# Interleaving the expert-weight split (fp16 high and bf16 low parts) with attention and router work on ACT and DVE, and releasing the MoE phase on an earlier index signal

A Trainium2 kernel in raw Bass, reviewed for correctness before it was run.

## The reference

~~~python
import numpy as np
import jax
import jax.numpy as jnp
def _softmax(x, axis=-1):
    return jax.nn.softmax(x, axis=axis)
def _gelu(x):
    return jax.nn.gelu(x, approximate=True)
def _silu(x):
    return jax.nn.silu(x)
def _sigmoid(x):
    return jax.nn.sigmoid(x)
def _layernorm(x, axis=-1, eps=1e-05):
    m = jnp.mean(x, axis=axis, keepdims=True)
    v = jnp.var(x, axis=axis, keepdims=True)
    return (x - m) / jnp.sqrt(v + eps)
def _scatter_add(tgt, idx, src, axis=0):
    return tgt.at[idx].add(src)
def _segment_sum(src, seg, n):
    return jax.ops.segment_sum(src, seg, n)
kernel_name = 'mk_flamingo_gated_d1_seqx_r8_6d6b5d'
def setup_inputs(seed: int=0):
    np.random.seed(seed)
    _w = jnp.asarray
    def _rec_inputs():
        import jax
        import jax.numpy as jnp
        _rk = jax.random.key(seed)
        x = 7.22e-05 + 1 * jax.random.normal(jax.random.fold_in(_rk, 1), (4, 256, 256), jnp.float32)
        _lenS = 256 - jax.random.randint(jax.random.fold_in(_rk, 7), (4,), 0, max(1, 256 // 4) + 1, jnp.int32)
        _lenS2 = 256 - jax.random.randint(jax.random.fold_in(_rk, 8), (4,), 0, max(1, 256 // 4) + 1, jnp.int32)
        _ctx_1024P = jax.random.normal(jax.random.fold_in(_rk, 11), (4, 16, 128), jnp.float32)
        _ctx_1024c = jax.random.dirichlet(jax.random.fold_in(_rk, 511), 0.3 * jnp.ones((16,), jnp.float32), (4, 256))
        _ctx_1024t = jnp.einsum('bsk,bkd->bsd', _ctx_1024c, _ctx_1024P)
        _ctx_1024t = _ctx_1024t * jax.lax.rsqrt(jnp.mean(jnp.square(_ctx_1024t)) + 1e-12) * 0.953939
        ctx_1024 = 2.81802e-05 + 1.00001 * (_ctx_1024t + 0.3 * jax.random.normal(jax.random.fold_in(_rk, 611), (4, 256, 128), jnp.float32))
        _g = jax.random.normal(jax.random.fold_in(_rk, 9001), (2, 1), jnp.float32)
        _g = jnp.sign(_g) * jnp.maximum(jnp.abs(_g), 1.0) + (_g == 0) * 1.0
        g_xattn = _g[0]
        g_ffn = _g[1]
        return (x, ctx_1024, g_xattn, g_ffn)
    x, ctx_1024, g_xattn, g_ffn = _rec_inputs()
    def _L0_xattn_setup():
        import jax, jax.numpy as jnp
        import numpy as np
        key = jax.random.key(seed)
        ks = jax.random.split(key, 6)
        B, L, N, C, D = (8, 64, 256, 128, 128)
        return {'teacher_logits': jax.random.normal(ks[0], (B, L, N), dtype=jnp.float32), 'teacher_features': jax.random.normal(ks[1], (B, N, C), dtype=jnp.float32), 'Wq': jax.random.normal(ks[2], (D, C), dtype=jnp.float32) * (1.0 / np.sqrt(C)), 'bq': jnp.zeros((D,), dtype=jnp.float32), 'Wk': jax.random.normal(ks[3], (D, C), dtype=jnp.float32) * (1.0 / np.sqrt(C)), 'bk': jnp.zeros((D,), dtype=jnp.float32)}
    _L0_xattn_all = _L0_xattn_setup()
    _L0_xattn_in = {k: v for k, v in _L0_xattn_all.items() if k in ('Wq', 'bq', 'Wk', 'bk')}
    del _L0_xattn_all
    def _L0_ffn_setup():
        import jax, jax.numpy as jnp
        import numpy as np
        TOP_K = 2
        def _gelu(v):
            return jax.nn.gelu(v, approximate=False)
        key = jax.random.key(seed)
        ks = jax.random.split(key, 7)
        B, T, D, I, E = (2, 256, 256, 1024, 8)
        s = 0.02
        return {'x': jax.random.normal(ks[0], (B, T, D), jnp.float32), 'rw1': jax.random.normal(ks[1], (D, D // 2), jnp.float32) * s, 'rw2': jax.random.normal(ks[2], (D // 2, E), jnp.float32) * s, 'w1': jax.random.normal(ks[3], (E, D, I), jnp.float32) * s, 'b1': jax.random.normal(ks[4], (E, I), jnp.float32) * s, 'w2': jax.random.normal(ks[5], (E, I, D), jnp.float32) * s, 'b2': jax.random.normal(ks[6], (E, D), jnp.float32) * s}
    _L0_ffn_all = _L0_ffn_setup()
    _L0_ffn_in = {k: v for k, v in _L0_ffn_all.items() if k in ('rw1', 'rw2', 'w1', 'b1', 'w2', 'b2')}
    del _L0_ffn_all
    return {'x': x, 'ctx_1024': ctx_1024, 'g_xattn': g_xattn, 'g_ffn': g_ffn, 'L0_xattn_Wq': _L0_xattn_in['Wq'], 'L0_xattn_bq': _L0_xattn_in['bq'], 'L0_xattn_Wk': _L0_xattn_in['Wk'], 'L0_xattn_bk': _L0_xattn_in['bk'], 'L0_ffn_rw1': _L0_ffn_in['rw1'], 'L0_ffn_rw2': _L0_ffn_in['rw2'], 'L0_ffn_w1': _L0_ffn_in['w1'], 'L0_ffn_b1': _L0_ffn_in['b1'], 'L0_ffn_w2': _L0_ffn_in['w2'], 'L0_ffn_b2': _L0_ffn_in['b2']}
def reference(x, ctx_1024, g_xattn, g_ffn, L0_xattn_Wq, L0_xattn_bq, L0_xattn_Wk, L0_xattn_bk, L0_ffn_rw1, L0_ffn_rw2, L0_ffn_w1, L0_ffn_b1, L0_ffn_w2, L0_ffn_b2):
    import jax
    import jax.numpy as jnp
    def _L0_xattn_ref(teacher_logits, teacher_features, Wq, bq, Wk, bk):
        import jax, jax.numpy as jnp
        import numpy as np
        query = jnp.einsum('bnc,dc->bnd', teacher_features, Wq) + bq
        key = jnp.einsum('bnc,dc->bnd', teacher_features, Wk) + bk
        energy = jnp.einsum('bnd,bmd->bnm', query, key)
        attention = jax.nn.softmax(energy, axis=-1)
        x_m = jnp.einsum('bln,bmn->blm', teacher_logits, attention)
        return x_m
    def _L0_ffn_ref(x, rw1, rw2, w1, b1, w2, b2):
        import jax, jax.numpy as jnp
        import numpy as np
        TOP_K = 2
        def _gelu(v):
            return jax.nn.gelu(v, approximate=False)
        logits = _gelu(x @ rw1) @ rw2
        probs = jax.nn.softmax(logits, axis=-1)
        wgt, idx = jax.lax.top_k(probs, TOP_K)
        E = w1.shape[0]
        out = jnp.zeros_like(x)
        for e in range(E):
            Ye = _gelu(x @ w1[e] + b1[e]) @ w2[e] + b2[e]
            Ce = _gelu(b1[e]) @ w2[e] + b2[e]
            for k in range(TOP_K):
                mask = idx[..., k] == e
                active = jnp.any(mask).astype(x.dtype)
                term = jnp.where(mask[..., None], Ye, Ce)
                out = out + active * wgt[..., k:k + 1] * term
        return out
    x = x + jnp.tanh(g_xattn[0]) * _L0_xattn_ref(_layernorm(x, axis=-1), ctx_1024, L0_xattn_Wq, L0_xattn_bq, L0_xattn_Wk, L0_xattn_bk)
    x = x + jnp.tanh(g_ffn[0]) * _L0_ffn_ref(_layernorm(x, axis=-1), L0_ffn_rw1, L0_ffn_rw2, L0_ffn_w1, L0_ffn_b1, L0_ffn_w2, L0_ffn_b2)
    return x
_drawn_inputs = setup_inputs
def setup_inputs(seed=0):
    import zlib
    import numpy as np
    out = dict(_drawn_inputs(seed))
    spreads = {'L0_xattn_bq': (0.0, 0.1), 'L0_xattn_bk': (0.0, 0.8)}
    factors = {'L0_ffn_rw1': 4.026,
     'L0_ffn_rw2': 4.023,
     'L0_ffn_w1': 3.576,
     'L0_ffn_b1': 8.0,
     'L0_ffn_w2': 3.378,
     'L0_ffn_b2': 4.822}
    for name, (base, spread) in spreads.items():
        noise = np.random.default_rng([zlib.crc32(name.encode()), seed]).standard_normal(out[name].shape)
        drawn = base * np.exp(spread * noise) if base else spread * noise
        out[name] = jnp.asarray(drawn.astype(out[name].dtype))
    for name, factor in factors.items():
        out[name] = (out[name] * factor).astype(out[name].dtype)
    return out
~~~

## The kernel before

This version passed the check below.

Parts that the change does not touch are left out, as marked.

~~~python
import concourse.bass as bass
from concourse import mybir
from contextlib import ExitStack
P = 128
B, L, D = 4, 256, 256
C = 128
TOK = B * L
T = TOK // P
N_EXP, HID, TOPK = 8, 1024, 2
DC = D // P
HC = HID // P
RH = 128
EPS = 1e-5
BLOCKS = (TOPK * TOK + N_EXP + N_EXP * (P - 1)) // P
ROWS_X = 1 + TOK + N_EXP
ZERO_TOKEN = 1 + TOK
SECOND = 2 * TOK
ROWS_Y = SECOND + TOK + 1
SKIP = 8 * TOK
QPE = 4
QUARTERS = QPE * N_EXP
QW = D * HID // P // 2
RING = 6
BIG = 1e30
C_ID, C_UP, C_IOTA = 0, P, 2 * P
C_DESC = 3 * P
C_LT = C_DESC + N_EXP
C_THR = C_LT + N_EXP * N_EXP
C_BLK = C_THR + N_EXP
C_TOK = C_BLK + BLOCKS
C_DUM = C_TOK + T
C_ALL = C_DUM + 1
def flamingo_moe_kernel(nc, x, ctx_in, g_x, g_f, Wq, bq, Wk, bk, rw1, rw2, w1, b1, w2, b2, consts, out):
    F32, F16, BF16, I32 = mybir.dt.float32, mybir.dt.float16, mybir.dt.bfloat16, mybir.dt.int32
    ALU = mybir.AluOpType
    ACT = mybir.ActivationFunctionType
    X = mybir.AxisListType.X
    ctx = ExitStack()
    with ctx:
        def sb(name, shape, dt):
            return ctx.enter_context(nc.sbuf_tensor(name, shape, dt))
        def sem(name):
            return ctx.enter_context(nc.semaphore(name))
        x_table = nc.dram_tensor("x_table", [ROWS_X, 2 * D], F16, kind="Internal").ap()
        y_table = nc.dram_tensor("y_table", [ROWS_Y, D], F32, kind="Internal").ap()
        w_hi = sb("w_hi", [P, QUARTERS, QW], F16)
        w_lo = sb("w_lo", [P, QUARTERS, QW], BF16)
        w1_hi, w1_lo = [w[:, :, :].rearrange("p (e q) n -> p e q n", q=QPE) for w in (w_hi, w_lo)]
        w2_hi, w2_lo = [w[:, :, :].rearrange("p (e j q) (c n) -> p e j (q c) n", j=2, q=2, n=D) for w in (w_hi, w_lo)]
        stage = sb("stage", [P, RING, QW], F32)
        w1_words = [w[:, :, :].bitcast(mybir.dt.int32).rearrange("p (e q) n -> p e (q n)", q=QPE) for w in (w_hi, w_lo)]
        w1f = stage[:, 0:4, :].rearrange("p (u h) n -> p u h n", u=2)
        w1f_hi = [w1f[:, u, 0, :].bitcast(F16).rearrange("p (d n) -> p d n", d=DC) for u in range(2)]
# ... lines 54 to 77 left out
        bqk = sb("bqk", [P, 2], F32)
        gate = sb("gate", [P, 2], F32)
        tg = sb("tg", [P, 2], F32)
        bns = sb("bns", [P, T, 6], F32)
        mv = sb("mv", [P, T, 2], F32)
# ... lines 83 to 94 left out
        TE = T * N_EXP
# ... lines 96 to 119 left out
        r_f = sb("r_f", [P, TOPK * T], F32)
        scol = sb("scol", [P, 1], F32)
        dumb = sb("dumb", [P, BLOCKS], F16)
        oh = lnT[:, :, :, :].rearrange("p a b n -> p (a b n)").bitcast(F16)
        ohb = oh[:, 0:TOPK * T * BLOCKS].rearrange("p (k n) -> p k n", n=BLOCKS)
        ohc = oh[:, TOPK * T * BLOCKS:2 * TOPK * T * BLOCKS].rearrange("p (k n) -> p k n", n=BLOCKS)
        ohr = prob[:, :, :, :].rearrange("p a b n -> p (a b n)").bitcast(F16).rearrange(
            "p (k n) -> p k n", n=P)
        ebf = sb("ebf", [P, BLOCKS], F32)
        eb = sb("eb", [P, BLOCKS], I32)
        gidx = sb("gidx", [P, BLOCKS], I32)
        yidx = sb("yidx", [P, BLOCKS], I32)
        yt1 = sb("yt1", [P, BLOCKS], F32)
        yt2 = sb("yt2", [P, BLOCKS], F32)
        gcol = sb("gcol", [P, 2], I32)
        ycol = sb("ycol", [P, 2], I32)
        held = sb("held", [P, 1], F32)
        z = sb("z", [P, T], F32)
        wk = sb("wk", [P, TOPK, T], F32)
        act_f = sb("act_f", [P, TOPK, N_EXP], F32)
        cat = sb("cat", [P, T, 2 * N_EXP], F32)
        catT = kT[0:2 * N_EXP, :]
        xg = probT[:, :, :, :].rearrange("p a b n -> p (a b n)").bitcast(F16).rearrange(
            "p (u n) -> p u n", u=4)
        xT = cfT[:, 0:2 * D].bitcast(F16).rearrange("p (u n) -> p u n", u=2)
        lnx_flat = lnx[:, :, :].rearrange("p t n -> p (t n)")
        hidden = [lnx_flat[:, 0:HID], lnx_flat[:, HID:2 * HID]]
        h_hi = cf[:, :, :].rearrange("p t n -> p (t n)").bitcast(F16).rearrange(
            "p (u c n) -> p u c n", u=2, c=HC)
        h_lo = lnT[:, :, :, :].rearrange("p a b n -> p (a b n)").bitcast(BF16).rearrange(
            "p (u c n) -> p u c n", u=2, c=HC)
        ysb = qT[:, 2 * L:4 * L].rearrange("p (u n) -> p u n", u=2)
        zrow = lnT[0:N_EXP, 0, 0, :].bitcast(F16)
        bank = [ctx.enter_context(nc.psum_tensor(f"bank{i}", [P, 512], F32)) for i in range(8)]
        ident = cst[:, C_ID:C_ID + P]
# ... lines 155 to 159 left out
        dcode = cst[:, C_DUM:C_DUM + 1]
        in_cst, in_ctx, in_wqk, in_x, in_gate = [sem(n) for n in ("in_cst", "in_ctx", "in_wqk", "in_x", "in_gate")]
        in_router, in_bias = sem("in_router"), sem("in_bias")
        in_w = [sem(f"in_w{r}") for r in range(RING)]
# ... lines 164 to 166 left out
        var_ready, std_ready, ln_ready = sem("var_ready"), sem("std_ready"), sem("ln_ready")
        tg_ready = sem("tg_ready")
        tr_w, tr_ctx = sem("tr_w"), sem("tr_ctx")
        wT_ready, ctxT_a, ctxT_v = sem("wT_ready"), sem("ctxT_a"), sem("ctxT_v")
# ... lines 171 to 175 left out
        split_ready, table_sent = sem("split_ready"), [sem("table_sent0"), sem("table_sent1")]
        choice_ready, counted, onehot_ready, codes_done, index_ready = [
            sem(n) for n in ("choice_ready", "counted", "onehot_ready", "codes_done", "index_ready")]
        dlg_ready, elg_ready, cat_ready = sem("dlg_ready"), sem("elg_ready"), sem("cat_ready")
        w1_fetched = sem("w1_fetched")
# ... lines 181 to 187 left out
        def by_dve(q):
            return q % QPE == QPE - 1
        def low_done(q):
            mine = [k for k in range(q + 1) if by_dve(k) == by_dve(q)]
            return (lo_dve if by_dve(q) else lo_pool), len(mine)
        JN = BLOCKS // 2
        block = ctx.enter_context(nc.Block())
        @block.sync
        def _(sp):
# ... lines 197 to 202 left out
            sp.dma_start(cb[N_EXP:2 * N_EXP, :], b2).then_inc(in_bias, 16)
            for q in range(QUARTERS):
                if q >= RING:
                    sp.wait_ge(hi_ready, q - RING + 1)
                    sp.wait_ge(*low_done(q - RING))
                e, half = q // QPE, q % 2
                if q % QPE < 2:
                    src = w1[e, P * half:P * half + P, :]
                    dst = stage[:, q % RING, :]
                else:
                    src = w2[e, HID // 2 * half:HID // 2 * (half + 1), :].rearrange("(c p) n -> p c n", p=P)
                    dst = stage[:, q % RING, :].rearrange("p (c n) -> p c n", n=D)
# ... lines 215 to 231 left out
        def _(pool):
            for q in range(QUARTERS):
                if not by_dve(q):
                    pool.wait_ge(hi_ready, q + 1)
                    nc.gpsimd.tensor_tensor(out=w_lo[:, q, :], in0=stage[:, q % RING, :], in1=w_hi[:, q, :],
                                            op=ALU.subtract).then_inc(lo_pool, 1)
            wait = pool.wait_ge
            def hold():
                nc.gpsimd.tensor_tensor(out=held[:, :], in0=cst[:, 0:1], in1=cst[:, 0:1], op=ALU.add)
            def gather(j, u):
                nc.gpsimd.tensor_copy(gcol[:, u:u + 1], gidx[:, bass.ds(2 * j + u, 1)]).then_inc(gcol_ready, 1)
                wait(gcol_ready, 2 * j + u + 1)
                hold()
                nc.gpsimd.indirect_dma_start(
                    out=xg[:, u, :], out_offset=None, in_=x_table,
                    in_offset=bass.IndirectOffsetOnAxis(ap=gcol[:, u:u + 1], axis=0)).then_inc(gathered[u], 16)
            def scatter(j, u):
                wait(y_ready, 2 * j + u + 1)
                nc.gpsimd.tensor_copy(ycol[:, u:u + 1], yidx[:, bass.ds(2 * j + u, 1)]).then_inc(ycol_ready, 1)
                wait(ycol_ready, 2 * j + u + 1)
                hold()
                nc.gpsimd.indirect_dma_start(
                    out=y_table, out_offset=bass.IndirectOffsetOnAxis(ap=ycol[:, u:u + 1], axis=0),
                    in_=ysb[:, u, :], in_offset=None, bounds_check=ROWS_Y - 1,
                    oob_is_err=False).then_inc(scattered[u], 16)
            pool.wait_ge(index_ready, 2)
            pool.wait_ge(in_cst, 16)
            pool.wait_ge(zero_sent, 32)
            for u in range(2):
                pool.wait_ge(table_sent[u], 32)
            for u in range(2):
                gather(0, u)
            def pair(j, first=False, last=False):
                if not last:
                    for u in range(2):
                        wait(tr_x, 2 * j + u + 1)
                        wait(gathered[u], 16 * (j + 1))
                        gather(j + 1, u)
                if not first:
                    if not isinstance(j, int) or j > 1:
                        wait(scattered[1], 16 * (j - 1))
                    scatter(j - 1, 1)
                    wait(scattered[0], 16 * j)
                scatter(j, 0)
            pair(0, first=True)
            pair(1)
            with pool.Fori(2, JN - 1) as j:
                pair(j)
            pair(JN - 1, last=True)
            wait(scattered[1], 16 * (JN - 1))
            scatter(JN - 1, 1)
        @block.scalar
        def _(act):
            act.dma_start(wqk[:, 0, :], Wq).then_inc(in_wqk, 16)
            act.dma_start(wqk[:, 1, :], Wk).then_inc(in_wqk, 16)
            act.dma_start(bqk[:, 0:1], bq.rearrange("(p a) -> p a", a=1)).then_inc(in_wqk, 16)
            act.dma_start(bqk[:, 1:2], bk.rearrange("(p a) -> p a", a=1)).then_inc(in_wqk, 16)
            act.dma_start(gate[:, 0:1], g_x.rearrange("(o a) -> o a", a=1).broadcast_to([P, 1])).then_inc(in_gate, 16)
            act.dma_start(gate[:, 1:2], g_f.rearrange("(o a) -> o a", a=1).broadcast_to([P, 1])).then_inc(in_gate, 16)
            def high(a, b):
                for q in range(a, b):
                    act.wait_ge(in_w[q % RING], 16 * (q // RING + 1))
                    nc.scalar.activation(w_hi[:, q, :], stage[:, q % RING, :], ACT.Copy).then_inc(hi_ready, 1)
            def stds(n):
                act.wait_ge(var_ready, n)
                nc.scalar.activation(rstd[:, :], rstd[:, :], ACT.Sqrt).then_inc(std_ready, 1)
            act.wait_ge(zero_ready, 1)
            act.dma_start(x_table[0:1, :], zrow[0:1, :]).then_inc(zero_sent, 16)
            act.dma_start(x_table[ZERO_TOKEN:ROWS_X, :], zrow).then_inc(zero_sent, 16)
            stds(1)
            act.wait_ge(in_gate, 32)
            nc.scalar.activation(tg[:, :], gate[:, :], ACT.Tanh).then_inc(tg_ready, 1)
            act.wait_ge(tr_ctx, 2)
            nc.scalar.activation(cfT[:, 512:1024], bank[2][:, :], ACT.Copy).then_inc(ctxT_a, 1)
            for h in range(2):
                act.wait_ge(q_done, h + 1)
                nc.scalar.activation(qT[:, 512 * h:512 * h + 512], bank[3 + h][:, :], ACT.Identity,
                                     bias=bqk[:, 0:1]).then_inc(q_ready, 1)
            high(0, 4)
            e_bank = [1, 2, 0, 7]
            def exps(b):
                act.wait_ge(max_ready, b + 1)
                if b >= 2:
                    act.wait_ge(tr_p, b - 1)
                for j in range(2):
                    nc.scalar.activation(prob[:, b % 2, j, :], bank[e_bank[b]][:, L * j:L * j + L], ACT.Exp,
                                         bias=nmax[:, 2 * b + j:2 * b + j + 1],
                                         accum_out=rsum[:, 2 * b + j:2 * b + j + 1]).then_inc(exp_ready, 1)
            def probT_copy(b):
                act.wait_ge(tr_p, b + 1)
                if b >= 2:
                    act.wait_ge(mixed, b - 1)
                nc.scalar.activation(probT[:, b % 2, :, :], bank[e_bank[b]][:, :].rearrange("p (c n) -> p c n", c=2),
                                     ACT.Copy).then_inc(probT_ready, 1)
            exps(0)
            exps(1)
            probT_copy(0)
            exps(2)
            probT_copy(1)
            exps(3)
            high(4, 6)
            probT_copy(2)
            high(6, 7)
            probT_copy(3)
            high(7, 9)
            stds(2)
            for b in range(B):
                act.wait_ge(tr_xn, b + 1)
                if b >= 2:
                    act.wait_ge(rh_done, b - 1)
                nc.scalar.activation(xnT[:, b % 2, :, :], bank[e_bank[b]][:, :].rearrange("p (c n) -> p c n", c=2),
                                     ACT.Copy).then_inc(xnT_ready, 1)
                act.wait_ge(rh_done, b + 1)
                if b >= 2:
                    act.wait_ge(logits, b - 1)
                nc.scalar.activation(rh[:, b % 2, :], bank[3 + b][:, 0:L], ACT.Gelu).then_inc(rh_ready, 1)
            for b in range(B):
                act.wait_ge(split_ready, b + 1)
                act.dma_start(x_table[1 + L * b:1 + L * b + L, :].rearrange("(j p) n -> p j n", p=P),
                              split[b][:, :, :]).then_inc(table_sent[b % 2], 16)
            act.wait_ge(dlg_ready, 1)
            nc.scalar.activation(elg[:, :, :], dlg[:, :, :], ACT.Exp).then_inc(elg_ready, 1)
            high(9, QUARTERS)
            act.wait_ge(index_ready, 2)
            def gelus(j, u):
                i = 2 * j + u
                e = act.value_load(eb[0:1, bass.ds(i, 1)], min_val=0, max_val=N_EXP - 1)
                if not isinstance(j, int) or j:
                    act.wait_ge(h_ready, 4 * i - 4)
                for half in range(2):
                    act.wait_ge(h_done, 2 * i + half + 1)
                    for c in range(4):
                        cc = 4 * half + c
                        last = nc.scalar.activation(hidden[u][:, cc * P:cc * P + P],
                                                    bank[(0 if u == 0 else 6) + half][:, c * P:c * P + P],
                                                    ACT.Gelu, bias=b1T[:, bass.ds(e * HC + cc, 1)])
                    last.then_inc(gelu_done, 1)
            for u in range(2):
                gelus(0, u)
            with act.Fori(1, JN) as j:
                for u in range(2):
                    gelus(j, u)
        @block.vector
        def _(dve):
            steps = [0]
            def step(ins):
                steps[0] += 1
                ins.then_inc(v_step, 1)
                dve.wait_ge(v_step, steps[0])
            def low(q):
                dve.wait_ge(hi_ready, q + 1)
                nc.vector.tensor_tensor(out=w_lo[:, q, :], in0=stage[:, q % RING, :], in1=w_hi[:, q, :],
# ... lines 384 to 392 left out
                step(last)
                nc.vector.tensor_scalar(rstd[:, :], mv[:, :, 1], EPS, None, ALU.add).then_inc(var_ready, 1)
            def normalise(n, ready):
                dve.wait_ge(std_ready, n)
                step(nc.vector.reciprocal(rstd[:, :], rstd[:, :]))
                for t in range(T):
                    nc.vector.tensor_scalar(lnx[:, t, :], xs[:, t, :], mv[:, t, 0:1], rstd[:, t:t + 1],
                                            ALU.subtract, ALU.mult).then_inc(ready, 1)
            nc.vector.memset(zrow, 0.0).then_inc(zero_ready, 1)
            dve.wait_ge(in_x, 16)
            variances(stats(0, T))
            dve.wait_ge(tr_w, 1)
            nc.vector.tensor_copy(wqkT[:, :, :], bank[0][:, 0:2 * C].rearrange("p (a n) -> p a n", a=2)).then_inc(wT_ready, 1)
            dve.wait_ge(tr_ctx, 1)
            nc.vector.tensor_copy(cfT[:, 0:512], bank[1][:, :]).then_inc(ctxT_v, 1)
            nc.vector.tensor_copy(b1T[:, :], bank[0][:, 2 * C:2 * C + HC * N_EXP]).then_inc(wT_ready, 1)
            for h in range(2):
                dve.wait_ge(k_done, h + 1)
                nc.vector.tensor_scalar(kT[:, 512 * h:512 * h + 512], bank[5 + h][:, :], bqk[:, 1:2], None,
                                        ALU.add).then_inc(k_ready, 1)
            normalise(1, ln_ready)
            e_bank = [1, 2, 0, 7]
            def maxima(b):
                dve.wait_ge(energy, b + 1)
                nc.vector.tensor_reduce(out=nmax[:, 2 * b:2 * b + 2],
                                        in_=bank[e_bank[b]][:, :].rearrange("p (j n) -> p j n", j=2),
                                        axis=X, op=ALU.max, negate=True).then_inc(max_ready, 1)
            def probs(b):
                dve.wait_ge(exp_ready, 2 * b + 2)
                step(nc.vector.reciprocal(rinv[:, 2 * b:2 * b + 2], rsum[:, 2 * b:2 * b + 2]))
                for j in range(2):
                    last = nc.vector.tensor_scalar(prob[:, b % 2, j, :], prob[:, b % 2, j, :],
                                                   rinv[:, 2 * b + j:2 * b + j + 1], None, ALU.mult)
                last.then_inc(prob_ready, 1)
            def lnT_copy(b):
# ... lines 428 to 432 left out
            def residual(b):
                dve.wait_ge(mixed, b + 1)
                if b == 0:
                    dve.wait_ge(tg_ready, 1)
                nc.vector.scalar_tensor_tensor(out=xs[:, 2 * b:2 * b + 2, :],
                                               in0=bank[3 + b][:, :].rearrange("p (j n) -> p j n", j=2),
                                               scalar=tg[:, 0:1], in1=xs[:, 2 * b:2 * b + 2, :],
                                               op0=ALU.mult, op1=ALU.add).then_inc(x2_ready, 1)
            def stats_of(b):
                dve.wait_ge(x2_ready, b + 1)
                return stats(2 * b, 2 * b + 2)
            maxima(0)
            maxima(1)
            dve.wait_ge(zero_sent, 32)
            lnT_copy(0)
            probs(0)
            maxima(2)
            lnT_copy(1)
            probs(1)
            maxima(3)
            residual(0)
            lnT_copy(2)
            probs(2)
            residual(1)
            lnT_copy(3)
            probs(3)
            stats_of(0)
            nc.vector.tensor_copy(ident16[:, :], ident)
            nc.vector.tensor_copy(identb[:, :], ident)
            nc.vector.tensor_copy(upper16[:, :], cst[:, C_UP:C_UP + P])
            nc.vector.tensor_copy(iota16[:, :], cst[:, C_IOTA:C_IOTA + P])
            nc.vector.memset(ones16[:, :], 1.0)
            nc.vector.memset(M16[:, 0:T - 1, :], 0.0)
            nc.vector.tensor_scalar(col0[:, :], cst[:, C_IOTA:C_IOTA + P], 0.0, None,
                                    ALU.is_equal).then_inc(small_ready, 1)
            residual(2)
            stats_of(1)
            residual(3)
            stats_of(2)
            variances(stats_of(3))
            normalise(2, xn_ready)
            for b in range(B):
                dve.wait_ge(xn_ready, 2 * b + 2)
                if b == 0:
                    dve.wait_ge(mixed, B)
                hi_p, lo_p = split[b][:, :, 0:D], split[b][:, :, D:2 * D].bitcast(BF16)
                step(nc.vector.tensor_copy(hi_p, lnx[:, 2 * b:2 * b + 2, :]))
                nc.vector.tensor_tensor(out=lo_p, in0=lnx[:, 2 * b:2 * b + 2, :], in1=hi_p,
                                        op=ALU.subtract).then_inc(split_ready, 1)
            low(3)
            low(7)
            def e_bc(ap):
                return ap.unsqueeze(1).broadcast_to(te)
            def t_bc(ap):
                return ap.unsqueeze(2).broadcast_to(te)
            dve.wait_ge(logits, B)
            lg_ps = bank[1][:, 0:T * N_EXP].rearrange("p (t e) -> p t e", t=T)
            step(nc.vector.tensor_copy(lg[:, :, :], lg_ps))
            for k in range(TOPK):
                src = lg[:, :, :] if k == 0 else lg2
                step(nc.vector.tensor_reduce(out=top[:, k, :], in_=src, axis=X, op=ALU.max))
                step(nc.vector.tensor_tensor(out=sc, in0=src, in1=t_bc(top[:, k, :]), op=ALU.is_equal))
                step(nc.vector.tensor_tensor(out=sc, in0=sc, in1=e_bc(desc), op=ALU.mult))
                step(nc.vector.tensor_reduce(out=pick[:, k, :], in_=sc, axis=X, op=ALU.max))
                step(nc.vector.tensor_tensor(out=E16[:, k, :, :], in0=e_bc(desc), in1=t_bc(pick[:, k, :]), op=ALU.is_equal))
                if k == 0:
                    step(nc.vector.scalar_tensor_tensor(out=lg2, in0=E16[:, 0, :, :], scalar=-BIG,
                                                        in1=lg[:, :, :], op0=ALU.mult, op1=ALU.add))
            nc.vector.tensor_tensor(out=M16[:, T - 1:2 * T - 1, :], in0=E16[:, 0, :, :], in1=E16[:, 1, :, :],
                                    op=ALU.add).then_inc(choice_ready, 1)
            nc.vector.tensor_tensor(out=dlg[:, :, :], in0=lg[:, :, :], in1=t_bc(top[:, 0, :]),
                                    op=ALU.subtract).then_inc(dlg_ready, 1)
            dve.wait_ge(counted, 1)
            step(nc.vector.tensor_reduce(out=tot[:, :, :],
                                         in_=bank[2][:, P:2 * P].rearrange("p (k t e) -> p k e t", k=TOPK, t=T),
                                         axis=X, op=ALU.add))
            step(nc.vector.tensor_tensor(out=nexp[:, :], in0=tot[:, 0, :], in1=tot[:, 1, :], op=ALU.add))
            ee = [P, N_EXP, N_EXP]
            step(nc.vector.tensor_tensor(out=ge[:, :, :], in0=nexp[:, :].unsqueeze(2).broadcast_to(ee),
                                         in1=thr.unsqueeze(1).broadcast_to(ee), op=ALU.is_ge))
            step(nc.vector.tensor_reduce(out=cnt[:, :], in_=ge[:, :, :], axis=X, op=ALU.add))
            step(nc.vector.tensor_scalar(cnt[:, :], cnt[:, :], 1.0, None, ALU.add))
            step(nc.vector.tensor_tensor(out=ge[:, :, :], in0=lt, in1=cnt[:, :].unsqueeze(1).broadcast_to(ee), op=ALU.mult))
            step(nc.vector.tensor_reduce(out=st_[:, :], in_=ge[:, :, :], axis=X, op=ALU.add))
            step(nc.vector.tensor_scalar(sbase[:, :], st_[:, :], float(P), 1.0, ALU.mult, ALU.add))
            step(nc.vector.tensor_tensor(out=slotb, in0=bank[2][:, 0:T * N_EXP].rearrange("p (t e) -> p t e", t=T),
                                         in1=e_bc(sbase[:, :]), op=ALU.add))
            kte = [P, TOPK, T * N_EXP]
            e2 = E16[:, :, :, :].rearrange("p k t e -> p k (t e)")
            sp2 = sprod.rearrange("p k t e -> p k (t e)")
# ... lines 523 to 551 left out
            code = bank[0][:, 0:BLOCKS]
            nc.vector.tensor_copy(gidx[:, :], code).then_inc(index_ready, 1)
            step(nc.vector.tensor_scalar(yt1[:, :], code, 0.0, float(SKIP), ALU.is_equal, ALU.mult))
            step(nc.vector.tensor_tensor(out=yt2[:, :], in0=yt1[:, :], in1=code, op=ALU.add))
            nc.vector.scalar_tensor_tensor(out=yidx[:, :], in0=bank[0][:, BLOCKS:2 * BLOCKS], scalar=float(SECOND),
                                           in1=yt2[:, :], op0=ALU.mult, op1=ALU.add).then_inc(index_ready, 1)
            dve.wait_ge(elg_ready, 1)
            step(nc.vector.tensor_reduce(out=z[:, :], in_=elg[:, :, :], axis=X, op=ALU.add))
            step(nc.vector.reciprocal(z[:, :], z[:, :]))
            step(nc.vector.tensor_tensor(out=sp2, in0=e2,
                                         in1=elg[:, :, :].rearrange("p t e -> p (t e)").unsqueeze(1).broadcast_to(kte),
                                         op=ALU.mult))
            step(nc.vector.tensor_reduce(out=wk[:, :, :], in_=sprod, axis=X, op=ALU.add))
            step(nc.vector.scalar_tensor_tensor(out=wk[:, :, :], in0=wk[:, :, :], scalar=tg[:, 1:2],
                                                in1=z[:, :].unsqueeze(1).broadcast_to([P, TOPK, T]),
                                                op0=ALU.mult, op1=ALU.mult))
            step(nc.vector.tensor_scalar(act_f[:, :, :], tot[:, :, :], 0.0, None, ALU.is_gt))
            for k in range(TOPK):
                step(nc.vector.tensor_tensor(out=dcat[:, k, :, :], in0=e_bc(act_f[:, k, :]), in1=E16[:, k, :, :],
                                             op=ALU.subtract))
                step(nc.vector.tensor_tensor(out=dcat[:, k, :, :], in0=dcat[:, k, :, :], in1=t_bc(wk[:, k, :]),
                                             op=ALU.mult))
                step(nc.vector.tensor_tensor(out=sprod[:, k, :, :], in0=e_bc(act_f[:, k, :]), in1=t_bc(wk[:, k, :]),
                                             op=ALU.mult))
            nc.vector.tensor_tensor(out=cat[:, :, 0:N_EXP], in0=dcat[:, 0, :, :], in1=dcat[:, 1, :, :], op=ALU.add)
            nc.vector.tensor_tensor(out=cat[:, :, N_EXP:2 * N_EXP], in0=sprod[:, 0, :, :], in1=sprod[:, 1, :, :],
                                    op=ALU.add).then_inc(cat_ready, 1)
            for q in range(3 * QPE - 1, QUARTERS, QPE):
                low(q)
            def xT_copy(j, u):
                i = 2 * j + u
                dve.wait_ge(tr_x, i + 1)
                if not isinstance(j, int) or j:
                    dve.wait_ge(h_done, 2 * i - 2)
                nc.vector.tensor_copy(xT[:, u, :].bitcast(I32),
                                      bank[2 + u][:, 0:D].bitcast(I32)).then_inc(xT_ready, 1)
            def hidden_split(j, u, half):
                i = 2 * j + u
                if half == 0 and (not isinstance(j, int) or j):
                    dve.wait_ge(y_done, i - 1)
                dve.wait_ge(gelu_done, 2 * i + half + 1)
                hs = hidden[u][:, 512 * half:512 * half + 512].rearrange("p (c n) -> p c n", n=P)
                hh, hl = h_hi[:, u, 4 * half:4 * half + 4, :], h_lo[:, u, 4 * half:4 * half + 4, :]
                nc.vector.tensor_copy(hh, hs).then_inc(h_ready, 1)
                dve.wait_ge(h_ready, 4 * i + 2 * half + 1)
                nc.vector.tensor_tensor(out=hl, in0=hs, in1=hh, op=ALU.subtract).then_inc(h_ready, 1)
            def y_copy(j, u):
                i = 2 * j + u
                dve.wait_ge(y_done, i + 1)
                if not isinstance(j, int) or j:
                    dve.wait_ge(scattered[u], 16 * j)
                nc.vector.tensor_copy(ysb[:, u, :], bank[4 + u][:, 0:D]).then_inc(y_ready, 1)
            def fetch_w1(i, u):
                e = dve.value_load(eb[0:1, bass.ds(i, 1)], min_val=0, max_val=N_EXP - 1)
                if not isinstance(i, int) or i > 3:
                    dve.wait_ge(h_done, 2 * i - 2)
                for h in range(2):
# ... lines 609 to 614 left out
            hidden_split(0, 0, 1)
            dve.wait_ge(*low_done(QUARTERS - 2))
            dve.wait_ge(lo_dve, N_EXP)
            fetch_w1(2, 0)
            hidden_split(0, 1, 0)
            y_copy(0, 0)
            def pair(j, last=False):
# ... lines 622 to 625 left out
                y_copy(j - 1, 1)
                if not last:
                    xT_copy(j + 1, 0)
                hidden_split(j, 0, 1)
                if not last:
                    fetch_w1(2 * j + 2, 0)
                hidden_split(j, 1, 0)
# ... lines 633 to 653 left out
        def _(pe):
# ... lines 655 to 668 left out
            for h in range(2):
                if h == 0:
                    pe.wait_ge(ctxT_v, 1)
                else:
                    pe.wait_ge(ctxT_a, 1)
                mm(bank[3 + h][:, :], wqkT[:, 0, :], cfT[:, 512 * h:512 * h + 512], start=True, stop=True).then_inc(q_done, 1)
# ... lines 675 to 754 left out
            n = T * N_EXP
            m2 = M16[:, :, :].rearrange("p t e -> p (t e)")
            mm(bank[2][:, P:2 * P], ones16[:, :], E16[:, :, :, :].rearrange("p k t e -> p (k t e)"), start=True, stop=True)
            mm(bank[2][:, 0:n], upper16[:, :], m2[:, (T - 1) * N_EXP:(2 * T - 1) * N_EXP], start=True, stop=False)
            for s in range(1, T):
                last = mm(bank[2][:, 0:n], ones16[:, :], m2[:, (T - 1 - s) * N_EXP:(2 * T - 1 - s) * N_EXP],
                          start=False, stop=(s == T - 1))
            last.then_inc(counted, 1)
            pe.wait_ge(onehot_ready, 1)
            mm(bank[0][:, 0:BLOCKS], col0[:, :], dumb[:, :], start=True, stop=False)
            for kt in range(TOPK * T):
                pe.wait_ge(onehot_ready, kt + 1)
                mm(bank[0][:, 0:BLOCKS], ohr[:, kt, :], ohc[:, kt, :], start=False, stop=(kt == TOPK * T - 1))
            for kt in range(T, TOPK * T):
                last = mm(bank[0][:, BLOCKS:2 * BLOCKS], ohr[:, kt, :], ohb[:, kt, :], start=(kt == T),
                          stop=(kt == TOPK * T - 1))
            last.then_inc(codes_done, 1)
            pe.wait_ge(index_ready, 2)
            def tokens_tr(j, u):
                pe.wait_ge(gathered[u], 16 * (j + 1))
                for c in range(2 * DC):
                    if c < DC:
                        last = tr(bank[2 + u][:, :].bitcast(F16)[:, P * c:P * c + P], xg[:, u, P * c:P * c + P], ident16[:, :])
                    else:
                        last = tr(bank[2 + u][:, :].bitcast(BF16)[:, P * c:P * c + P],
                                  xg[:, u, P * c:P * c + P].bitcast(BF16), identb[:, :])
                last.then_inc(tr_x, 1)
            def expert_of(i):
                return pe.value_load(eb[0:1, bass.ds(i, 1)], min_val=0, max_val=N_EXP - 1)
            experts = [pe.alloc_register(f"expert_{n}") for n in ("before", "even")]
            def load_experts(j):
                for k, r in enumerate(experts):
                    pe.load(r, eb[0:1, bass.ds(2 * j - 1 + k, 1)])
            def up(i, u, e, c):
                if c == 0:
# ... lines 790 to 793 left out
                xl = xT[:, u, D:2 * D].bitcast(BF16).rearrange("p (d n) -> p d n", d=DC)
                o = bank[(0 if u == 0 else 6) + c // 4][:, (c % 4) * P:(c % 4 + 1) * P]
                cs = slice(c * P, (c + 1) * P)
                for d in range(DC):
                    if e is None:
                        wh, wl = w1f_hi[u][:, d, cs], w1f_lo[u][:, d, cs]
                    else:
                        wh, wl = w1_hi[:, bass.ds(e, 1), d, cs], w1_lo[:, bass.ds(e, 1), d, cs]
                    mm(o, wh, xh[:, d, :], start=(d == 0), stop=False)
# ... lines 803 to 815 left out
            tokens_tr(0, 0)
            pe.wait_ge(*low_done(QPE - 1))
            pe.wait_ge(*low_done(QPE - 2))
            tokens_tr(0, 1)
            e0 = expert_of(0)
            for c in range(HC):
                up(0, 0, e0, c)
            pe.wait_ge(*low_done(2 * QPE - 1))
            pe.wait_ge(*low_done(2 * QPE - 2))
            tokens_tr(1, 0)
            e1 = expert_of(1)
            for c in range(HC):
                up(1, 1, e1, c)
                down(0, 0, e0, c)
            pe.wait_ge(*low_done(QUARTERS - 1))
            pe.wait_ge(*low_done(QUARTERS - 2))
            def pair(j, last=False):
                i = 2 * j
                ea, eb_ = [pe.snap(r, min_val=0, max_val=N_EXP - 1) for r in experts]
                tokens_tr(j, 1)
                for c in range(HC):
                    up(i, 0, None, c)
                    down(i - 1, 1, ea, c)
                if not last:
                    load_experts(j + 1)
                    tokens_tr(j + 1, 0)
# ... lines 842 to 865 left out
_INS = ['x', 'ctx_1024', 'g_xattn', 'g_ffn', 'L0_xattn_Wq', 'L0_xattn_bq', 'L0_xattn_Wk', 'L0_xattn_bk',
# ... lines 867 to 882 left out
def kernel(**inputs):
# ... lines 884 to 889 left out
    for name in _INS:
        a = _np.ascontiguousarray(inputs[name])
        arrays[f"in_{name}"] = a
        args.append(nc.dram_tensor(f"in_{name}", a.shape, _mybir.dt.from_np(a.dtype), kind="ExternalInput").ap())
    a = shape_constants()
    arrays["in_consts"] = a
    args.append(nc.dram_tensor("in_consts", a.shape, _mybir.dt.from_np(a.dtype), kind="ExternalInput").ap())
    args.append(nc.dram_tensor("out_0", (B, L, D), _mybir.dt.float32, kind="ExternalOutput").ap())
# ... lines 898 to 901 left out
~~~

## The change

The change spreads the conversion of the 32 expert-weight quarters over the attention and router phases, so that ACT's `high` copies and DVE's `low` subtractions fill the gaps where those engines wait for PE. The router loop on ACT is broken into `xnT_copy`, `router_gelu` and `send` steps that are software-pipelined with the weight copies. Pool, PE and ACT start the expert phase once `gidx` is ready (`index_ready` 1), and only the first scatter waits for `yidx`. A dummy Gelu into `warm` brings in the activation table before the first expert block.

~~~diff
--- before.py
+++ after.py
@@ -133,8 +133,9 @@
         yt2 = sb("yt2", [P, BLOCKS], F32)
         gcol = sb("gcol", [P, 2], I32)
         ycol = sb("ycol", [P, 2], I32)
         held = sb("held", [P, 1], F32)
+        warm = sb("warm", [P, 1], F32)
         z = sb("z", [P, T], F32)
         wk = sb("wk", [P, TOPK, T], F32)
         act_f = sb("act_f", [P, TOPK, N_EXP], F32)
         cat = sb("cat", [P, T, 2 * N_EXP], F32)
@@ -253,9 +254,9 @@
                 nc.gpsimd.indirect_dma_start(
                     out=y_table, out_offset=bass.IndirectOffsetOnAxis(ap=ycol[:, u:u + 1], axis=0),
                     in_=ysb[:, u, :], in_offset=None, bounds_check=ROWS_Y - 1,
                     oob_is_err=False).then_inc(scattered[u], 16)
-            pool.wait_ge(index_ready, 2)
+            pool.wait_ge(index_ready, 1)
             pool.wait_ge(in_cst, 16)
             pool.wait_ge(zero_sent, 32)
             for u in range(2):
                 pool.wait_ge(table_sent[u], 32)
@@ -266,9 +267,11 @@
                     for u in range(2):
                         wait(tr_x, 2 * j + u + 1)
                         wait(gathered[u], 16 * (j + 1))
                         gather(j + 1, u)
-                if not first:
+                if first:
+                    wait(index_ready, 2)
+                else:
                     if not isinstance(j, int) or j > 1:
                         wait(scattered[1], 16 * (j - 1))
                     scatter(j - 1, 1)
                     wait(scattered[0], 16 * j)
@@ -298,17 +301,21 @@
             act.wait_ge(zero_ready, 1)
             act.dma_start(x_table[0:1, :], zrow[0:1, :]).then_inc(zero_sent, 16)
             act.dma_start(x_table[ZERO_TOKEN:ROWS_X, :], zrow).then_inc(zero_sent, 16)
             stds(1)
-            act.wait_ge(in_gate, 32)
-            nc.scalar.activation(tg[:, :], gate[:, :], ACT.Tanh).then_inc(tg_ready, 1)
+            high(0, 1)
             act.wait_ge(tr_ctx, 2)
             nc.scalar.activation(cfT[:, 512:1024], bank[2][:, :], ACT.Copy).then_inc(ctxT_a, 1)
+            high(1, 2)
             for h in range(2):
                 act.wait_ge(q_done, h + 1)
                 nc.scalar.activation(qT[:, 512 * h:512 * h + 512], bank[3 + h][:, :], ACT.Identity,
                                      bias=bqk[:, 0:1]).then_inc(q_ready, 1)
-            high(0, 4)
+                if h == 0:
+                    high(2, 4)
+            act.wait_ge(in_gate, 32)
+            nc.scalar.activation(tg[:, :], gate[:, :], ACT.Tanh).then_inc(tg_ready, 1)
+            high(4, 6)
             e_bank = [1, 2, 0, 7]
             def exps(b):
                 act.wait_ge(max_ready, b + 1)
                 if b >= 2:
@@ -326,34 +333,54 @@
             exps(0)
             exps(1)
             probT_copy(0)
             exps(2)
+            high(6, 8)
             probT_copy(1)
             exps(3)
-            high(4, 6)
+            high(8, 10)
             probT_copy(2)
-            high(6, 7)
+            high(10, 12)
             probT_copy(3)
-            high(7, 9)
+            high(12, 15)
             stds(2)
-            for b in range(B):
+            high(15, 16)
+            def xnT_copy(b):
                 act.wait_ge(tr_xn, b + 1)
                 if b >= 2:
                     act.wait_ge(rh_done, b - 1)
                 nc.scalar.activation(xnT[:, b % 2, :, :], bank[e_bank[b]][:, :].rearrange("p (c n) -> p c n", c=2),
                                      ACT.Copy).then_inc(xnT_ready, 1)
+            def router_gelu(b):
                 act.wait_ge(rh_done, b + 1)
                 if b >= 2:
                     act.wait_ge(logits, b - 1)
                 nc.scalar.activation(rh[:, b % 2, :], bank[3 + b][:, 0:L], ACT.Gelu).then_inc(rh_ready, 1)
-            for b in range(B):
+            def send(b):
                 act.wait_ge(split_ready, b + 1)
                 act.dma_start(x_table[1 + L * b:1 + L * b + L, :].rearrange("(j p) n -> p j n", p=P),
                               split[b][:, :, :]).then_inc(table_sent[b % 2], 16)
+            xnT_copy(0)
+            xnT_copy(1)
+            router_gelu(0)
+            high(16, 17)
+            xnT_copy(2)
+            router_gelu(1)
+            high(17, 18)
+            xnT_copy(3)
+            router_gelu(2)
+            send(0)
+            send(1)
+            high(18, 19)
+            router_gelu(3)
+            send(2)
+            send(3)
+            high(19, 22)
             act.wait_ge(dlg_ready, 1)
             nc.scalar.activation(elg[:, :, :], dlg[:, :, :], ACT.Exp).then_inc(elg_ready, 1)
-            high(9, QUARTERS)
-            act.wait_ge(index_ready, 2)
+            high(22, QUARTERS)
+            nc.scalar.activation(warm[:, :], tg[:, 0:1], ACT.Gelu)
+            act.wait_ge(index_ready, 1)
             def gelus(j, u):
                 i = 2 * j + u
                 e = act.value_load(eb[0:1, bass.ds(i, 1)], min_val=0, max_val=N_EXP - 1)
                 if not isinstance(j, int) or j:
@@ -406,8 +433,10 @@
             dve.wait_ge(tr_ctx, 1)
             nc.vector.tensor_copy(cfT[:, 0:512], bank[1][:, :]).then_inc(ctxT_v, 1)
             nc.vector.tensor_copy(b1T[:, :], bank[0][:, 2 * C:2 * C + HC * N_EXP]).then_inc(wT_ready, 1)
             for h in range(2):
+                if h == 1:
+                    low(3)
                 dve.wait_ge(k_done, h + 1)
                 nc.vector.tensor_scalar(kT[:, 512 * h:512 * h + 512], bank[5 + h][:, :], bqk[:, 1:2], None,
                                         ALU.add).then_inc(k_ready, 1)
             normalise(1, ln_ready)
@@ -449,8 +478,9 @@
             maxima(2)
             lnT_copy(1)
             probs(1)
             maxima(3)
+            low(7)
             residual(0)
             lnT_copy(2)
             probs(2)
             residual(1)
@@ -466,8 +496,9 @@
             nc.vector.tensor_scalar(col0[:, :], cst[:, C_IOTA:C_IOTA + P], 0.0, None,
                                     ALU.is_equal).then_inc(small_ready, 1)
             residual(2)
             stats_of(1)
+            low(11)
             residual(3)
             stats_of(2)
             variances(stats_of(3))
             normalise(2, xn_ready)
@@ -478,10 +509,10 @@
                 hi_p, lo_p = split[b][:, :, 0:D], split[b][:, :, D:2 * D].bitcast(BF16)
                 step(nc.vector.tensor_copy(hi_p, lnx[:, 2 * b:2 * b + 2, :]))
                 nc.vector.tensor_tensor(out=lo_p, in0=lnx[:, 2 * b:2 * b + 2, :], in1=hi_p,
                                         op=ALU.subtract).then_inc(split_ready, 1)
-            low(3)
-            low(7)
+                if b % 2 == 0:
+                    low(15 + 2 * b)
             def e_bc(ap):
                 return ap.unsqueeze(1).broadcast_to(te)
             def t_bc(ap):
                 return ap.unsqueeze(2).broadcast_to(te)
@@ -501,8 +532,9 @@
             nc.vector.tensor_tensor(out=M16[:, T - 1:2 * T - 1, :], in0=E16[:, 0, :, :], in1=E16[:, 1, :, :],
                                     op=ALU.add).then_inc(choice_ready, 1)
             nc.vector.tensor_tensor(out=dlg[:, :, :], in0=lg[:, :, :], in1=t_bc(top[:, 0, :]),
                                     op=ALU.subtract).then_inc(dlg_ready, 1)
+            low(23)
             dve.wait_ge(counted, 1)
             step(nc.vector.tensor_reduce(out=tot[:, :, :],
                                          in_=bank[2][:, P:2 * P].rearrange("p (k t e) -> p k e t", k=TOPK, t=T),
                                          axis=X, op=ALU.add))
@@ -575,9 +607,9 @@
                                              op=ALU.mult))
             nc.vector.tensor_tensor(out=cat[:, :, 0:N_EXP], in0=dcat[:, 0, :, :], in1=dcat[:, 1, :, :], op=ALU.add)
             nc.vector.tensor_tensor(out=cat[:, :, N_EXP:2 * N_EXP], in0=sprod[:, 0, :, :], in1=sprod[:, 1, :, :],
                                     op=ALU.add).then_inc(cat_ready, 1)
-            for q in range(3 * QPE - 1, QUARTERS, QPE):
+            for q in range(7 * QPE - 1, QUARTERS, QPE):
                 low(q)
             def xT_copy(j, u):
                 i = 2 * j + u
                 dve.wait_ge(tr_x, i + 1)
@@ -768,9 +800,9 @@
             for kt in range(T, TOPK * T):
                 last = mm(bank[0][:, BLOCKS:2 * BLOCKS], ohr[:, kt, :], ohb[:, kt, :], start=(kt == T),
                           stop=(kt == TOPK * T - 1))
             last.then_inc(codes_done, 1)
-            pe.wait_ge(index_ready, 2)
+            pe.wait_ge(index_ready, 1)
             def tokens_tr(j, u):
                 pe.wait_ge(gathered[u], 16 * (j + 1))
                 for c in range(2 * DC):
                     if c < DC:
~~~

## The check

The check is the build for the chip, then a run in the instruction-level simulator with its race detector on. The run must end, and the outputs must be finite and agree with the reference within bounds. The ways it can end:

A. it passes
B. a data race: two accesses to the same memory (SBUF, PSUM or DRAM) that nothing orders, a PSUM bank conflict among them
C. a semaphore race: a wait that different increments can meet, or an increment or clear that is not ordered with a wait and can change what the wait sees
D. deadlock or hang: instructions wait on each other for ever, whether the build finds the cycle, the simulator stops, or the run times out
E. NaN or inf turns up in an output or on the way
F. wrong values: finite, but they differ from the reference by more than the check allows
G. a read of memory that was never written or still holds another tile's data, or an access out of bounds
H. the build refuses the kernel: no space, an operand or instruction that the hardware rules do not allow, or a check of the builder such as low-precision accumulation
I. the chip stops the program with an error

## The review, before the run

The riskiest area is the new interleave of `high` on ACT with `low` on DVE. Both are in-order streams, and each now waits for the other in the middle of other work.

**Ring rule.** SP loads quarter q after `hi_ready >= q-5` and `low_done(q-6)`. `low(q)` waits `hi_ready >= q+1`. Pool does every non-DVE quarter and depends only on `hi_ready`.

**DVE lows up to the split loop, against ACT order:**
- `low(3)` needs `hi_ready` 4. ACT reaches `high(2, 4)` after `q_done` 1, which needs only DVE's earlier copies. Safe.
- `low(7)` needs 8. `high(6, 8)` follows `exps(2)`, which needs `max_ready` 3 and `tr_p` 1. Both come from DVE work issued before `low(7)`. Safe.
- `low(11)` needs 12. `high(10, 12)` follows `probT_copy(2)`, which needs `probs(2)` and `mixed` 1, both earlier. Safe.
- `low(15)`, at b=0 of the split loop, needs 16. `high(15, 16)` sits right after `stds(2)`, and its slot needs only Pool's low 9. Safe.

**`low(19)`, at b=2 of the split loop.** `low(15 + 2 * b)` is inside `for b in range(B)`, after that trip's `split_ready` increment. At this point `split_ready` is 3, and DVE stops at `dve.wait_ge(hi_ready, 20)`.

The ACT copies issued before the last sends are 0, 1, 2–3, 4–5, 6–7, 8–9, 10–11, 12–14, 15, 16, 17 and 18. That is 19 copies, so `hi_ready` is 19.

ACT then runs `router_gelu(3)`, `send(2)` and `send(3)`. `send(2)` needs `split_ready` 3 and passes. `send(3)` executes `act.wait_ge(split_ready, 4)`.

The fourth increment is DVE's trip b=3, which lies behind `low(19)`. The twentieth `hi_ready` increment is the first copy of `high(19, 22)`, which lies behind `send(3)`. No other visible code increments either semaphore. ACT waits on DVE and DVE waits on ACT, whatever the timing.

The old order had no such cycle: `low(3)` and `low(7)` followed the whole split loop, and quarters 0–8 were copied before the sends.

**After that point, supposing it were reached:**
- `low(23)` follows `dlg_ready`, and ACT's `high(22, QUARTERS)` follows the Exp that `dlg_ready` frees. Safe.
- `high(29)` needs low 23, so ACT can finish all highs before lows 27 and 31.
- DVE still performs eight lows (3, 7, …, 31), so `lo_dve >= N_EXP` is reachable.

**`index_ready` 1.**
- Pool needs only `gidx` for gathers, and `wait(index_ready, 2)` stands before the first scatter reads `yidx`.
- PE could overwrite bank 0 while DVE still reads it for `yt1`, `yt2` and `yidx`. `up(0, 0, …)` must consume `xT`, whose copy DVE issues after `yidx`. The wait is in omitted lines, but it is needed for the data.
- Bank 2's counts are read before `gidx`. `eb` should likewise be written before it, though those lines are omitted.
- Both increments come from DVE in program order.

**Router reorder.** `xnT_copy(1)` now precedes `router_gelu(0)`. This requires PE to issue transpose 1 before it waits for `rh_ready` 1. That code is not shown, so it is a second, lesser doubt.

**Other items.**
- `tg` is consumed by DVE behind `tg_ready`. The read in `warm` is ordered after Tanh through `residual` and `var_ready` 2.
- `warm` is written once and never read, and four bytes per partition is a negligible space cost.
- Numerics are unchanged: the same copies and subtractions in a different order.

The place that deserves the least trust is `low(19)` inside the split loop against `send(3)` before `high(19, 22)`.

Chances: A 3%, B 2%, C 1%, D 91%, E 0.5%, F 0.5%, G 0.5%, H 1%, I 0.5%.

Forecast: D

## The result

The version deadlocked.

~~~text
DeadlockException: Deadlock detected!
simulate(): machine quiescent with 61 timeline(s) still parked — deadlock:
  core 0 I-1000: parked on DeviceAcquire { device: Engine { engine: DVE, component: WAIT_STAGE }, role: OTHER, parts: DeviceParts { mask: 65535, mode: 0 } }
  core 0 I-1002: parked on DeviceAcquire { device: Engine { engine: DVE, component: WAIT_STAGE }, role: OTHER, parts: DeviceParts { mask: 65535, mode: 0 } }
  core 0 I-1004: parked on DeviceAcquire { device: Engine { engine: DVE, component: WAIT_STAGE }, role: OTHER, parts: DeviceParts { mask: 65535, mode: 0 } }
  core 0 I-1006: parked on DeviceAcquire { device: Engine { engine: DVE, component: WAIT_STAGE }, role: OTHER, parts: DeviceParts { mask: 65535, mode: 0 } }
  core 0 I-1008: parked on DeviceAcquire { device: Engine { engine: DVE, component: WAIT_STAGE }, role: OTHER, parts: DeviceParts { mask: 65535, mode: 0 } }
  core 0 I-1010: parked on DeviceAcquire { device: Engine { engine: DVE, component: WAIT_STAGE }, role: OTHER, parts: DeviceParts { mask: 65535, mode: 0 } }
  core 0 I-1012: parked on DeviceAcquire { device: Engine { engine: DVE, component: WAIT_STAGE }, role: OTHER, parts: DeviceParts { mask: 65535, mode: 0 } }
  core 0 I-1014: parked on DeviceAcquire { device: Engine { engine: DVE, component: WAIT_STAGE }, role: OTHER, parts: DeviceParts { mask: 65535, mode: 0 } }
  core 0 I-1016: parked on DeviceAcquire { device: Engine { engine: DVE, component: ISSUE_QUEUE }, role: OTHER, parts: DeviceParts { mask: 65535, mode: 0 } }
  core 0 I-123: parked on SemWait { wait: SyncWait { sync_type: semaphore, id: 113, ant_name: Some("hi_ready"), wait_mode: sem_ge_imm, wait_value: Some(20), wait_reg: None }, receive_overhead_ns: 0 }
  core 0 I-1567: parked on DeviceAcquire { device: Engine { engine: PE, component: WAIT_STAGE }, role: OTHER, parts: DeviceParts { mask: 65535, mode: 0 } }
  core 0 I-1567: parked on SemWait { wait: SyncWait { sync_type: semaphore, id: 152, ant_name: Some("choice_ready"), wait_mode: sem_ge_imm, wait_value: Some(1), wait_reg: None }, receive_overhead_ns: 29 }
  core 0 I-1568: parked on DeviceAcquire { device: Engine { engine: PE, component: WAIT_STAGE }, role: OTHER, parts: DeviceParts { mask: 65535, mode: 0 } }
  core 0 I-1569: parked on DeviceAcquire { device: Engine { engine: PE, component: WAIT_STAGE }, role: OTHER, parts: DeviceParts { mask: 65535, mode: 0 } }
  core 0 I-1570: parked on DeviceAcquire { device: Engine { engine: PE, component: WAIT_STAGE }, role: OTHER, parts: DeviceParts { mask: 65535, mode: 0 } }
[cut]
~~~

## The repair

A later version passed the same check. Against the failing version:

~~~diff
--- before.py
+++ after.py
@@ -473,22 +473,22 @@
             maxima(0)
             maxima(1)
             dve.wait_ge(zero_sent, 32)
             lnT_copy(0)
             probs(0)
             maxima(2)
             lnT_copy(1)
             probs(1)
             maxima(3)
-            low(7)
             residual(0)
             lnT_copy(2)
             probs(2)
+            low(7)
             residual(1)
             lnT_copy(3)
             probs(3)
             stats_of(0)
             nc.vector.tensor_copy(ident16[:, :], ident)
             nc.vector.tensor_copy(identb[:, :], ident)
             nc.vector.tensor_copy(upper16[:, :], cst[:, C_UP:C_UP + P])
             nc.vector.tensor_copy(iota16[:, :], cst[:, C_IOTA:C_IOTA + P])
             nc.vector.memset(ones16[:, :], 1.0)
@@ -504,20 +504,20 @@
             normalise(2, xn_ready)
             for b in range(B):
                 dve.wait_ge(xn_ready, 2 * b + 2)
                 if b == 0:
                     dve.wait_ge(mixed, B)
                 hi_p, lo_p = split[b][:, :, 0:D], split[b][:, :, D:2 * D].bitcast(BF16)
                 step(nc.vector.tensor_copy(hi_p, lnx[:, 2 * b:2 * b + 2, :]))
                 nc.vector.tensor_tensor(out=lo_p, in0=lnx[:, 2 * b:2 * b + 2, :], in1=hi_p,
                                         op=ALU.subtract).then_inc(split_ready, 1)
-                if b % 2 == 0:
-                    low(15 + 2 * b)
+                if b % 3 == 0:
+                    low(15 + b // 3 * QPE)
             def e_bc(ap):
                 return ap.unsqueeze(1).broadcast_to(te)
             def t_bc(ap):
                 return ap.unsqueeze(2).broadcast_to(te)
             dve.wait_ge(logits, B)
             lg_ps = bank[1][:, 0:T * N_EXP].rearrange("p (t e) -> p t e", t=T)
             step(nc.vector.tensor_copy(lg[:, :, :], lg_ps))
             for k in range(TOPK):
                 src = lg[:, :, :] if k == 0 else lg2
~~~

## Which parts matter

Each of these was run through the same check:

- only the part of the repair at lines 482 to 482 (from `low(7)`) of the failing version: deadlocked, as before
- only the part of the repair at lines 486 to 486 (from `residual(1)`) of the failing version: failed with a data race ("RaceCondition: Single-core race (core 0) / READ(stage) without proper synchronization with prior op WRITE(stage) that updates in_w1 to 48, but this READ only waited on in_w1 >= 32. The prior op is SDMA packets on HWDGE queue of SP (qSPDynamicHW) engines 0,1,2,3,4,5,6,7,8,9,10,11,12,13,14,15 (#20 on engine 0). / Prior Instruction I-88 :  SP DMACopy wait:S[lo_dve]>=2 out=[dt.float32@stage_set+1024:[[6144, 128], [1, 1024]]] in=[dt.float32@in_L0_ffn_w1_set+917504:[[1024, 128], [1, 1024]]] queue=qSPDynamicHW mode=Copy oob_is_err=True cce_op=AluOpType.bypass s")
- only the part of the repair at lines 513 to 514 (from `if b % 2 == 0:`) of the failing version: passed the check

## Why

**The fault.** The cycle runs through two in-order engines.

DVE, in the split loop, issues in this order: trip b=2 increments `split_ready` to 3 and runs `low(15 + 2 * b)`, which is `low(19)`. Trip b=3 then increments `split_ready` to 4. `low(19)` begins with `dve.wait_ge(hi_ready, q + 1)`, so it needs 20.

ACT issues, in order: `high(18, 19)`, `router_gelu(3)`, `send(2)`, `send(3)`, `high(19, 22)`. The copies before `send(3)` cover quarters 0 to 18, one increment each, so `hi_ready` stands at 19. `send(3)` executes `act.wait_ge(split_ready, b + 1)` and needs 4.

The waiter on DVE is `low(19)`. Its holder, the first copy of `high(19, 22)`, stands behind `send(3)` on ACT. The waiter on ACT is `send(3)`. Its holder, the fourth `split_ready` increment, stands behind `low(19)` on DVE. No timing can break this.

**The tool text.** `hi_ready` with `wait_value: Some(20)` fits. Two visible places ask for 20: `low(19)`, and SP's `sp.wait_ge(hi_ready, q - RING + 1)` at q=25, since 25 - 6 + 1 = 20. SP should be held there as well, as a victim outside the cycle. The print does not name the engine of I-123. In the race message above, I-88 is SP's load of quarter 13, and the DVE instructions parked here are numbered from I-1000, so I-123 is most likely SP's wait, and DVE's own line for `low(19)` is then not among those printed. The DVE instructions parked on `WAIT_STAGE` and `ISSUE_QUEUE` agree with a held DVE queue. The wait on `choice_ready` 1 follows, because DVE increments it only after the split loop. ACT's own parked line is not among those printed, so its stop at `split_ready` 4 rests on the code.

**The repair.** The runs of parts decide.

- The lines from `if b % 2 == 0:` pass alone. With `if b % 3 == 0:` and `low(15 + b // 3 * QPE)`, trip 0 runs `low(15)` and trip 3 runs `low(19)`. The fourth `split_ready` increment now comes before `low(19)`, so `send(3)` passes and `high(19, 22)` supplies the twentieth `hi_ready`. The cycle is gone. This is a cure, since no wait was dropped or weakened.
- Deleting the first `low(7)` alone deadlocked as before.
- Adding the second `low(7)` alone leaves two of them and makes a different fault. The write's source offset 917504 is 3 × 262144 + 131072, which is `w1[3]`, second half, quarter 13. Its ring slot is 13 % 6 = 1, matching `stage_set+1024`. That load waits `lo_dve` 2, which the first `low(7)` already gives. The second `low(7)` also reads slot 1 (7 % 6), ordered only after the load that brought `in_w1` to 32. So load 13 may overwrite what it reads.

Moving `low(7)` as a pair was not run by itself; it is not needed to cure this deadlock, since the split-loop lines pass without it. No timing is shown, so whether the move gains anything is not settled.

## On a chip

It would hang on a chip too: the cycle lies in the program order of two engines, and the Trainium skill (PSUM — Partial Sum Buffer) says that ScalarE and VectorE queues are strict FIFO. The skill's page Debugging Trainium Hangs lists an unsatisfiable set of semaphore waits as a cause of hangs, with the run ending in an exec timeout. This was not run on a chip.

## The review in hindsight

The review forecast D and named the right pair of waits. The deciding step was to list every `high` call before the last send and add up the quarters: "That is 19 copies, so `hi_ready` is 19." It set this against the 20 that `low(19)` needs. It then placed the fourth `split_ready` increment behind `low(19)` and the twentieth `hi_ready` increment behind `send(3)`, which closes the cycle without any assumption about timing.

The places it marked safe are supported by the run with only the split-loop lines changed. That run kept `low(7)` where it was, the router reorder and the `index_ready` 1 waits, and it passed. Its lesser doubt, that `xnT_copy(1)` before `router_gelu(0)` might clash with PE code left out, proved harmless in that same run.

The review did not mention that SP at q=25 also waits for `hi_ready` 20. That wait is a consequence and does not affect the verdict.

## What to carry to other kernels

When filler work is moved between steps of a handshake, write out both in-order streams and, at each new wait, count the increments the other engine has issued by then and which wait stands in front of the next one. Do this for every trip: here `low(15)` at b=0 was harmless, and only `low(19)` at b=2 closed the cycle. Where a semaphore counts finished work, a piece done twice reads its ring slot again after its first count may have released the slot, as the run with two `low(7)` calls showed; by the code, the extra increment also puts the count ahead of the later pieces.
